# A change to a kernel

A Trainium2 kernel in raw Bass. Each change is traced through the code before it is run; then its result is given, and at the end why.

## The inputs

From the reference program:

~~~python
kernel_name = 'mk_macaron_d2_jaxref_r8_86cc9d'
~~~

The reference program's inputs, by name, type and shape:

~~~text
L0_attn_x: float32 [4, 1024, 128]
L0_attn_w_in: float32 [384, 128]
L0_attn_b_in: float32 [384]
L0_attn_w_out: float32 [128, 128]
L0_attn_b_out: float32 [128]
L0_ffn_gate_w: float32 [16, 128]
L0_ffn_gate_bias: float32 [16]
L0_ffn_w1: float32 [16, 64, 128]
L0_ffn_w2: float32 [16, 128, 64]
L0_ffn_w3: float32 [16, 64, 128]
L0_ffn_ws1: float32 [64, 128]
L0_ffn_ws2: float32 [128, 64]
L0_ffn_ws3: float32 [64, 128]
L1_attn_ln1_w: float32 [128]
L1_attn_ln1_b: float32 [128]
L1_attn_Wqk: float32 [32, 128]
L1_attn_bqk: float32 [32]
L1_attn_Wv: float32 [256, 128]
L1_attn_bv: float32 [256]
L1_attn_Wg: float32 [256, 128]
L1_attn_bg: float32 [256]
L1_attn_Wo: float32 [128, 256]
L1_attn_bo: float32 [128]
L1_attn_ln2_w: float32 [128]
L1_attn_ln2_b: float32 [128]
L1_attn_gamma: float32 [4, 32]
L1_attn_beta: float32 [4, 32]
L1_attn_pos_emb: float32 [65]
L1_ffn_router_w: float32 [8, 128]
L1_ffn_w_gate: float32 [8, 256, 128]
L1_ffn_w_up: float32 [8, 256, 128]
L1_ffn_w_down: float32 [8, 128, 256]
~~~

## The kernel

This version passes the check below. Parts that the changes do not touch are left out, as marked.

~~~python
from contextlib import ExitStack
import numpy as np
import concourse.bass as bass
from concourse import mybir
F32 = mybir.dt.float32
F32R = mybir.dt.float32r
BF16 = mybir.dt.bfloat16
ALU = mybir.AluOpType
ACT = mybir.ActivationFunctionType
AX = mybir.AxisListType
P = 128
D = 128
B, S = 4, 1024
T = B * S
NT = T // P
G = 512
NG = T // G
TG = G // P
# ... lines 19 to 23 left out
H, DH = 16, 8
HG = 4
SPAN = 64
QK, HV = 32, 256
NPOS = 33
# ... lines 29 to 31 left out
def pack_layout():
    at, lay = 0, {}
# ... lines 34 to 39 left out
def constants():
    lay, n = pack_layout()
    c = np.zeros((P, n), np.float32)
    def put(name):
        a, b = lay[name]
        return c[:, a:b]
# ... lines 46 to 57 left out
    qlow, klow = (r >= 8) & (r < 16), (r >= 16) & (r < 24)
# ... lines 59 to 68 left out
    put("cos")[:] = np.tile(np.cos(ang), (P // half, 1))
    put("sin")[:] = np.tile(np.concatenate([-np.sin(ang), np.sin(ang)]), (P // QK, 1))
# ... lines 71 to 75 left out
def phase_setup(nc, k, a, layer):
    first = layer == 0
    NC, NSEL = (C0, C0) if first else (C1, E1)
    lay, npack = pack_layout()
    with ExitStack() as ctx:
        def sb(name, shape, dt=F32):
            return ctx.enter_context(nc.sbuf_tensor(f"{name}{layer}", shape, dt))
        def sem(name):
            return ctx.enter_context(nc.semaphore(name))
        raw = sb("raw", [P, 3, NC * P])
# ... lines 86 to 88 left out
        def sem(name):
            return ctx.enter_context(nc.semaphore(f"setup{layer}_{name}"))
        consts_in, x_in, cleared, small_in = sem("consts_in"), sem("x_in"), sem("cleared"), sem("small_in")
        w_in = [sem(f"w_in{n}") for n in range(3)]
        turned, high_done, low_done = sem("turned"), sem("high_done"), sem("low_done")
# ... lines 94 to 167 left out
def phase_moe(nc, k, tag, layer, turn_no):
    first = layer == 0
    NC = C0 if first else C1
# ... lines 171 to 176 left out
    def rows(g):
        return (g - g0) * G
    with ExitStack() as ctx:
        def sem(name):
            if name not in k.moe_sems:
                k.moe_sems[name] = k.for_layer(nc.semaphore(f"moe{layer}_{name}"))
            return k.moe_sems[name]
        def sb(name, shape, dt=F32):
            return ctx.enter_context(nc.sbuf_tensor(f"{tag}_{name}", shape, dt))
# ... lines 186 to 201 left out
        xt_turned, xh_done, xl_done = sem("xt_turned"), sem("xh_done"), sem("xl_done")
# ... lines 203 to 221 left out
        def _(pe):
# ... lines 223 to 244 left out
            def up_and_gate(g, q, c):
# ... lines 246 to 249 left out
                ws = slice(c * P, (c + 1) * P)
# ... lines 251 to 264 left out
            def project(g, q, c):
                n = (q * NC + c) % 2
                ws = slice(c * P, (c + 1) * P)
# ... lines 268 to 311 left out
        def _(act):
# ... lines 313 to 338 left out
            def high(g, q, c):
# ... lines 340 to 376 left out
        def _(pool):
# ... lines 378 to 380 left out
            def low(g, q, c):
# ... lines 382 to 405 left out
        def _(dve):
            def stats(g, q):
# ... lines 408 to 410 left out
            def aggr(g, q):
# ... lines 412 to 417 left out
                dve.tensor_scalar(veps[:], mv[:, :, 1], EPS, None, ALU.add).then_inc(eps_done, 1)
            def norm(g, q):
# ... lines 420 to 424 left out
            def xl(g, q):
                dve.wait_ge(xh_done, g + 1)
# ... lines 427 to 429 left out
            def step(ins, g):
# ... lines 431 to 480 left out
            def r4(g, q):
                ins = dve.scalar_tensor_tensor(comb[:, :, 0:NE], mark[:, :, 0:NE], TAKEN, sig[:, :, 0:NE],
# ... lines 483 to 489 left out
                dve.tensor_tensor(cstack[:, :, 32:32 + NE].bitcast(F32R), comb[:, :, 0:NE],
                                  cstack[:, :, 0:NE], ALU.subtract).then_inc(route, 1)
                count[0] += 1
                assert count[0] == ROUTE, count[0]
            def add(g):
                dve.wait_ge(y_turned, g + 1)
                dve.scalar_tensor_tensor(k.x[:, bass.ds(rows(g), G)], misc, 0.5, k.x[:, bass.ds(rows(g), G)],
                                         ALU.mult, ALU.add).then_inc(y_added, 1)
            def scale(g, q, c):
# ... lines 499 to 502 left out
                dve.tensor_tensor(scl[:, n, :], sil[:, n, :], comb_ps[:, comb_bank(q, c), :], ALU.mult).then_inc(scaled, 1)
            def hide(g, q, c):
# ... lines 505 to 509 left out
                dve.tensor_tensor(hid[:, n, :], scl[:, n, :], up_ps[:, n, :], ALU.mult).then_inc(hidden, 1)
# ... lines 511 to 533 left out
                body(g0 + 2 * i, 0, True)
                body(g0 + 2 * i + 1, 1, True)
            body(g0 + NG - 2, 0, True)
            body(g0 + NG - 1, 1, False)
            add(g0 + NG - 1)
def phase_attention(nc, k, a):
    NB = S // P
    HALF = S // G
    SECTIONS = B * H // HG
    SCALE = float(np.float32(1.0 / np.sqrt(DH)))
    UNITS = [(qg, kb) for qg in range(HALF) for kb in range(TG * (qg + 1))]
    NU = len(UNITS)
# ... lines 546 to 556 stand in the diff
        qg, kb = UNITS[u]
        return G - max(0, kb - TG * qg) * P
    def order():
        weight = [columns(u) + P for u in range(NU)]
        begin = [sum(weight[:u]) / sum(weight) for u in range(NU)]
        def at(unit):
            return unit // NU + begin[unit % NU]
        timed = []
        def put(t, *entry):
            timed.append((t, len(timed), entry))
# ... lines 567 to 587 stand in the diff
                    put(at(g) + pair * weight[u] / sum(weight) / 2, "score", n, u, pair)
                if u in DIAG:
                    put(at(g) + weight[u] / sum(weight) / 2, "mask", n, u)
                put(at(g + 2) + 0.001, "pv", n, u)
            for qg in range(HALF):
                last = n * NU + TG * (qg + 1) * (qg + 2) // 2 - 1
                put(at(last + 2) + 0.002, "oevac", n, qg)
                put(at(last + 4) + 0.002, "ot", n, qg)
            if hg == HG - 1:
                for h in range(HALF):
                    put(n + 1.35 + 0.05 * h, "ont", b, h)
                    put(n + 1.5 + 0.05 * h, "wo", b, h)
        return [entry for _, _, entry in sorted(timed)]
    ORDER = order()
    SMALL = ("ln", "vt", "vtok", "proj", "max", "maxt", "ot", "ont", "wo")
    RING = 3
    SLOT = {}
    for entry in ORDER:
        if entry[0] in SMALL:
            SLOT[entry] = len(SLOT)
    with ExitStack() as ctx:
        def sb(name, shape, dt=F32):
# ... lines 610 to 697 stand in the diff
        def fill(pe, *entry):
            n = SLOT[entry]
            if n >= RING:
                pe.wait_ge(emptied[n % RING], n // RING)
            return ring[:, n % RING, :], filled[n % RING]
        def content(eng, *entry):
            n = SLOT[entry]
            eng.wait_ge(filled[n % RING], n // RING + 1)
            return ring[:, n % RING, :], emptied[n % RING]
        def drained(eng, *entry):
            n = SLOT[entry]
            eng.wait_ge(emptied[n % RING], n // RING + 1)
        def unit_of(n, u):
            return n * NU + u
        def walk(parts):
            for kind, *at in ORDER:
                if kind in parts:
                    parts[kind](*at)
        block = ctx.enter_context(nc.Block())
        @block.tensor
        def _(pe):
            def ln(b, h):
                bank, full = fill(pe, "ln", b, h)
                if h == 0:
                    pe.wait_ge(norm_done, b + 1)
                for t in range(TG):
                    mm = pe.transpose(bank[:, t * P:(t + 1) * P], xn[:, h * TG + t, :], k.ident)
                mm.then_inc(full, 1)
            def three(bank, full, wh, wl, h):
                cut = slice(h * G, (h + 1) * G)
                pe.matmul(bank, wh, xn_h[:, cut], start=True, stop=False)
                pe.matmul(bank, wh, xn_l[:, cut], start=False, stop=False)
                pe.matmul(bank, wl, xn_h[:, cut], start=False, stop=True).then_inc(full, 1)
# ... lines 731 to 757 stand in the diff
                        mm = pe.matmul(bank[:, at - P:at], ident_b[:], causal_b[:], start=False, stop=True,
                                       skip_group_check=True)
                mm.then_inc(full, 1)
            def maxt(n):
                bank, full = fill(pe, "maxt", n)
# ... lines 763 to 769 stand in the diff
                    pe.wait_ge(max_in, 32 * (n + 1))
# ... lines 771 to 779 stand in the diff
                b, hg = n // HG, n % HG
                qg, kb = UNITS[u]
                c = columns(u)
                if u in DIAG:
                    pe.wait_ge(masked, n * len(DIAG) + DIAG.index(u) + 1)
                else:
                    pe.wait_ge(exped, 2 * unit + 2)
                if kb == 0 and n + qg > 0:
                    pe.wait_ge(o_copied, HALF * n + qg)
                if u == 0 and hg == 0:
                    drained(pe, "vtok", b, HALF - 1)
                for j in range(HG):
                    at = (hg * HG + j) * VH
                    mm = pe.matmul(o_ps[32 * j:32 * j + 32, G - c:G], v_aug[:, b % 2, kb, at:at + 32],
                                   probs[:, unit % NPROB, j, 0:c], start=kb == 0, stop=kb == TG * (qg + 1) - 1,
                                   tile_position=(0, 32 * j), skip_group_check=True)
                mm.then_inc(attended, 1)
            def ot(n, qg):
                bank, full = fill(pe, "ot", n, qg)
                pe.wait_ge(o_copied, HALF * n + qg + 1)
                for t in range(TG):
                    mm = pe.transpose(bank[:, t * P:(t + 1) * P], o_sb[:, qg, t * P:(t + 1) * P], k.ident)
                mm.then_inc(full, 1)
            def ont(b, h):
                bank, full = fill(pe, "ont", b, h)
                drained(pe, "ot", b * HG + HG - 1, h)
                for t in range(TG):
                    mm = pe.transpose(bank[:, t * P:(t + 1) * P], o_tok[:, h * TG + t, :], k.ident)
                mm.then_inc(full, 1)
            def wo(b, h):
                bank, full = fill(pe, "wo", b, h)
                drained(pe, "ont", b, h)
                for t in range(TG):
                    mm = pe.matmul(bank[:, t * P:(t + 1) * P], on_t[:, (h * TG + t) * P:(h * TG + t + 1) * P], wo_t[:],
                                   start=True, stop=True, skip_group_check=True)
                mm.then_inc(full, 1)
            walk(dict(ln=ln, vt=vt, vtok=vtok, proj=proj, max=peak, maxt=maxt, score=score, pv=pv, ot=ot, ont=ont,
                      wo=wo))
        @block.scalar
        def _(act):
            def ln(b, h):
                bank, _ = content(act, "ln", b, h)
# ... lines 822 to 828 stand in the diff
                    act.wait_ge(attended, (b - 1) * HG * NU)
# ... lines 830 to 841 stand in the diff
                    act.wait_ge(max_in, 32 * n)
                act.activation(m_t[:], bank[0:2 * HG * NB, 0:P], ACT.Copy).then_inc(empty, 1)
            def score(n, u, pair):
                unit = unit_of(n, u)
                c = columns(u)
                if pair == 0 and unit >= NPROB:
                    act.wait_ge(attended, unit - NPROB + 1)
                act.wait_ge(scored, 2 * unit + pair + 1)
                act.activation(probs[:, unit % NPROB, 2 * pair:2 * pair + 2, 0:c], score_ps[:, pair, :, 0:c], ACT.Exp,
                               scale=SCALE).then_inc(exped, 1)
            def oevac(n, qg):
                act.wait_ge(attended, unit_of(n, (TG, NU)[qg]))
                if n > 0:
                    drained(act, "ot", n - 1, qg)
                act.activation(o_sb[:, qg, :], o_ps, ACT.Copy).then_inc(o_copied, 1)
            def ont(b, h):
                bank, empty = content(act, "ont", b, h)
                if b > 0:
                    drained(act, "wo", b - 1, h)
                act.activation(on_t[:, h * G:(h + 1) * G], bank, ACT.Copy).then_inc(empty, 1)
            walk(dict(ln=ln, vt=vt, vtok=vtok, proj=proj, maxt=maxt, score=score, oevac=oevac, ont=ont))
        @block.gpsimd
        def _(pool):
            def norm(b):
                pool.wait_ge(eps_done, b + 1)
                pool.tensor_tensor(rstd[:], veps[:], k.neghalf[:, 0:NB], ALU.pow).then_inc(rstd_done, 1)
                pool.wait_ge(rstd_done, b + 1)
                if b > 0:
                    drained(pool, "ln", b - 1, HALF - 1)
                for t in range(NB):
# ... lines 872 to 892 stand in the diff
                now = probs[:, unit % NPROB, :, 0:P]
                pool.affine_select(now, now, pattern=[[0, HG], [1, P]], base=0, channel_multiplier=-1,
                                   compare_op=ALU.is_ge, fill=0.0).then_inc(masked, 1)
            def wo(b, h):
                step = b * HALF + h
# ... lines 898 to 913 stand in the diff
            def stats(b):
                if b > 0:
                    dve.wait_ge(norm_done, b)
                for t in range(NB):
                    ins = dve.bn_stats(st[:, t, :], k.x[:, b * S + t * P:b * S + (t + 1) * P])
                ins.then_inc(stats_done, 1)
                dve.wait_ge(stats_done, b + 1)
                pause(dve, k)
                for t in range(NB):
                    ins = dve.bn_aggr(mv[:, t, :], st[:, t, :])
                ins.then_inc(aggr_done, 1)
                dve.wait_ge(aggr_done, b + 1)
                dve.tensor_scalar(veps[:], mv[:, :, 1], EPS, None, ALU.add).then_inc(eps_done, 1)
            def ln(b, h):
                bank, empty = content(dve, "ln", b, h)
# ... lines 929 to 934 stand in the diff
                    dve.wait_ge(neg_steps, 3 * n - 2)
                dve.tensor_reduce(mx[:, j, MAXTO[i]], bank.rearrange("p (n c) -> p n c", n=PARTS[i]), AX.X, ALU.max)\
                   .then_inc(empty, 1)
            def neg(n):
                for j in range(HG):
                    drained(dve, "max", n, j, len(MAXB) - 1)
                dve.tensor_reduce(nm[:].rearrange("p (j q o) -> p j o q", q=NB // 2, o=2),
                                  mx[:].rearrange("p j (o q s) -> p j o q s", o=2, s=4), AX.X, ALU.max, negate=True)\
                   .then_inc(neg_steps, 1)
                dve.wait_ge(neg_steps, 3 * n + 1)
                if n > 0:
                    drained(dve, "maxt", n - 1)
                dve.tensor_copy(mst[:, 0:HG * NB].bitcast(F32R), nm[:]).then_inc(neg_steps, 1)
# ... lines 948 to 950 left out
            def ot(n, qg):
                bank, empty = content(dve, "ot", n, qg)
                b, hg = n // HG, n % HG
                o = bank.rearrange("p (t j d) -> p t j d", j=HG, d=32)
                dve.reciprocal(rec[:, qg], o[:, :, :, DH:VH]).then_inc(rec_done, 1)
                dve.wait_ge(rec_done, HALF * n + qg + 1)
                if b > 0 and hg == 0:
                    drained(dve, "ont", b - 1, qg)
                dst = o_tok[:, qg * TG:(qg + 1) * TG, hg * 32:hg * 32 + 32].rearrange("p t (j d) -> p t j d", d=DH)
                dve.tensor_tensor(dst, o[:, :, :, 0:DH], rec[:, qg].broadcast_to([P, TG, HG, DH]), ALU.mult)\
                   .then_inc(empty, 1)
            def wo(b, h):
                bank, empty = content(dve, "wo", b, h)
                step = b * HALF + h
                dve.tensor_tensor(y[:], bank.rearrange("p (t d) -> p t d", d=D),
                                  bo[:].unsqueeze(1).broadcast_to([P, TG, D]), ALU.add).then_inc(empty, 1)
                drained(dve, "wo", b, h)
                if step > 0:
                    dve.wait_ge(x_added, step)
                dve.tensor_scalar(ypos[:], y[:], 0.0, None, ALU.max).then_inc(y_steps, 1)
# ... lines 971 to 977 stand in the diff
    EC = HV // P
    NBANK = 7
    BLOCKS = ((0, 0, 0), (0, 32, 1), (1, 0, 2), (1, 64, 3))
    FIRST = [(kind, r, 0) for r in range(2) for kind in ("stats", "norm")]
    BODY = [("ln", 0, h) for h in range(HALF)]
    BODY += [("proj", v, h) for h in range(HALF) for v in range(4)] + [("stats", 0, 1)]
    BODY += [("v", 0, t) for t in range(NB // 2)]
    BODY += [("gate", c, h) for c in range(EC) for h in range(HALF)]
    BODY += [("ktok", 0, h) for h in range(HALF)] + [("norm", 0, 1)] + [("att", 0, h) for h in range(HALF)]
    BODY += [("kv", 0, 0), ("stats", 1, 1)]
    BODY += [("out", c, 0) for c in range(EC)] + [("norm", 1, 1)] + [("out", c, 1) for c in range(EC)]
    BODY += [("y", 0, h) for h in range(HALF)] + [("tail", 0, 0)]
    SHARED = ("ln", "proj", "v", "gate", "ktok", "att", "out", "y")
    NBODY = sum(e[0] in SHARED for e in BODY)
    assert NBODY % NBANK == 0
    with ExitStack() as ctx:
        def sb(name, shape, dt=F32):
            return ctx.enter_context(nc.sbuf_tensor(f"gau_{name}", shape, dt))
        def sem(name):
            return ctx.enter_context(nc.semaphore(f"gau_{name}"))
        lay, _ = pack_layout()
        wqk_raw, wv_raw, wg_raw, wo_raw = (sb("wqk_raw", [P, P]), sb("wv_raw", [P, EC, P]), sb("wg_raw", [P, EC, P]),
                                           sb("wo_raw", [P, HV]))
        wqk_h, wqk_l = sb("wqk_h", [P, 4, P], F32R), sb("wqk_l", [P, 4, P], F32R)
        wv_h, wv_l = sb("wv_h", [P, HV], F32R), sb("wv_l", [P, HV], F32R)
# ... lines 1003 to 1006 left out
        bv_raw, bv_row, ones = sb("bv_raw", [1, HV]), sb("bv_row", [P, HV], F32R), sb("ones", [P, P], F32R)
        bo, ln2w, ln2b = sb("bo", [P, D]), sb("ln2w", [P, D]), sb("ln2b", [P, D])
        pos, dval = sb("pos", [P, NPOS]), sb("dval", [P, NPOS])
        rel, bias, picked = sb("rel", [P, P]), sb("bias", [P, P]), sb("picked", [P, P, NPOS])
# ... lines 1011 to 1016 left out
        stack = sb("stack", [P, 2, S])
# ... lines 1018 to 1026 left out
        w_in, p_in, zeroed, turned, high_done, rel_steps = (sem(s) for s in
# ... lines 1028 to 1030 left out
        with nc.Block() as block:
            @block.sync
            def _(sp):
                sp.wait_ge(zeroed, 1)
                sp.dma_start(wqk_raw[0:QK, :], a["L1_attn_Wqk"]).then_inc(w_in, 16)
                sp.dma_start(wv_raw[:], a["L1_attn_Wv"].rearrange("(c p) d -> p c d", p=P)).then_inc(w_in, 16)
                sp.dma_start(wg_raw[:], a["L1_attn_Wg"].rearrange("(c p) d -> p c d", p=P)).then_inc(w_in, 16)
                sp.dma_start(wo_raw[:], a["L1_attn_Wo"]).then_inc(w_in, 16)
                sp.dma_start(bv_raw[:], a["L1_attn_bv"].rearrange("(o n) -> o n", o=1)).then_inc(w_in, 16)
                for c in range(EC):
                    sp.dma_start(bg[:, c:c + 1], a["L1_attn_bg"][c * P:(c + 1) * P].rearrange("(n o) -> n o", o=1))\
                      .then_inc(w_in, 16)
                sp.dma_start(ln1w[:], a["L1_attn_ln1_w"].rearrange("(n o) -> n o", o=1)).then_inc(w_in, 16)
                sp.dma_start(ln1b[:], a["L1_attn_ln1_b"].rearrange("(n o) -> n o", o=1)).then_inc(w_in, 16)
                sp.dma_start(bo[:], a["L1_attn_bo"].partition_broadcast(P)).then_inc(w_in, 16)
                sp.dma_start(ln2w[:], a["L1_attn_ln2_w"].partition_broadcast(P)).then_inc(w_in, 16)
                sp.dma_start(ln2b[:], a["L1_attn_ln2_b"].partition_broadcast(P)).then_inc(w_in, 16)
                sp.dma_start(pos[:], a["L1_attn_pos_emb"][0:NPOS].partition_broadcast(P)).then_inc(w_in, 16)
                sp.dma_start(cos[:], a["consts"][:, slice(*lay["cos"])]).then_inc(w_in, 16)
                sp.dma_start(sin[:], a["consts"][:, slice(*lay["sin"])]).then_inc(w_in, 16)
                sp.dma_start(dval[:], a["consts"][:, slice(*lay["dval"])]).then_inc(w_in, 16)
            @block.scalar
            def _(act):
                act.wait_ge(zeroed, 1)
                n = 0
                for stk, row, which in BLOCKS:
                    for swap in range(2):
                        for c, name in enumerate(params):
                            src = a[name] if c == 0 else a[name][which]
# ... lines 1060 to 1065 left out
                act.wait_ge(turned, 1)
                src = shared[:, 0, 0:QK].rearrange("p (s n) -> p s n", n=half)
# ... lines 1068 to 1075 left out
                act.activation(wo_t[:], shared[:, 2, 0:HV], ACT.Copy).then_inc(high_done, 1)
                act.wait_ge(p_in, 16 * n)
            @block.gpsimd
            def _(pool):
# ... lines 1080 to 1083 left out
                pool.memset(bv_row[:].bitcast(F32), 0.0).then_inc(zeroed, 1)
# ... lines 1085 to 1087 left out
            def _(pe):
                pe.wait_ge(w_in, 16 * 16)
# ... lines 1090 to 1094 left out
                mm.then_inc(turned, 1)
            @block.vector
            def _(dve):
                dve.wait_ge(high_done, 1)
                src = shared[:, 0, 0:QK].rearrange("p (s n) -> p s n", n=half)
# ... lines 1100 to 1109 left out
                dve.wait_ge(w_in, 16 * 16)
                dve.tensor_copy(rel[:], k.const("outside")).then_inc(rel_steps, 1)
# ... lines 1112 to 1117 left out
                dve.tensor_reduce(bias[:], picked[:], AX.X, ALU.add).then_inc(rel_steps, 1)
                dve.wait_ge(rel_steps, 4)
                dve.tensor_tensor(rel[:], rel[:], bias[:], ALU.add).then_inc(rel_steps, 1)
        filled = [sem(f"filled{n}") for n in range(NBANK)]
        emptied = [sem(f"emptied{n}") for n in range(NBANK)]
        ln_steps, rstd_done, xt_done, x_h_done, x_l_done = (sem(s) for s in
            ("ln_steps", "rstd_done", "xt_done", "x_h_done", "x_l_done"))
        silu_done, rot = sem("silu_done"), sem("rot")
        kv_done, kv_out, att_steps = sem("kv_done"), sem("kv_out"), sem("att_steps")
        y_steps, rstd2_done = sem("y_steps"), sem("rstd2_done")
# ... lines 1128 to 1130 left out
        def walk(eng, parts):
            def run(entries, b):
                use = 0
                for kind, x, z in entries:
                    if kind in parts:
                        parts[kind](b, x, z, use)
                    if kind in SHARED:
                        use += 1
            run(FIRST, 0)
            with eng.Fori(0, B - 1) as b:
                run(BODY, b)
            run([e for e in BODY if e[0] not in ("stats", "norm")], B - 1)
        def use_of(b, use):
            return use % NBANK, use // NBANK + b * (NBODY // NBANK)
        def fill(pe, b, use):
            q, before = use_of(b, use)
            pe.wait_ge(emptied[q], before + 1)
            return shared[:, q, :], filled[q]
        def content(eng, b, use):
            q, before = use_of(b, use)
            eng.wait_ge(filled[q], before + 1)
            return shared[:, q, :], emptied[q]
# ... lines 1153 to 1157 left out
        def _(pe):
            def ln(b, _, h, use):
                bank, full = fill(pe, b, use)
# ... lines 1161 to 1163 left out
                mm.then_inc(full, 1)
            def three(bank, full, wh, wl, h):
                pe.matmul(bank, wh, x_h[:, h * G:(h + 1) * G], start=True, stop=False)
                pe.matmul(bank, wh, x_l[:, h * G:(h + 1) * G], start=False, stop=False)
                pe.matmul(bank, wl, x_h[:, h * G:(h + 1) * G], start=False, stop=True).then_inc(full, 1)
            def proj(b, v, h, use):
                bank, full = fill(pe, b, use)
                pe.wait_ge(x_l_done, HALF * b + h + 1)
                three(bank, full, wqk_h[:, v, :], wqk_l[:, v, :], h)
            def val(b, _, t2, use):
                bank, full = fill(pe, b, use)
# ... lines 1175 to 1182 left out
            def gates(b, c, h, use):
                bank, full = fill(pe, b, use)
                three(bank, full, wg_h[:, c * P:(c + 1) * P], wg_l[:, c * P:(c + 1) * P], h)
            def ktok(b, _, h, use):
                bank, full = fill(pe, b, use)
# ... lines 1188 to 1192 left out
            def attn(b, _, h, use):
                bank, full = fill(pe, b, use)
# ... lines 1195 to 1206 left out
            def out(b, c, h, use):
                bank, full = fill(pe, b, use)
# ... lines 1209 to 1217 left out
            def ys(b, _, h, use):
                bank, full = fill(pe, b, use)
# ... lines 1220 to 1229 left out
        def _(act):
            def ln(b, _, h, use):
                bank, empty = content(act, b, use)
# ... lines 1233 to 1236 left out
            def proj(b, v, h, use):
                bank, empty = content(act, b, use)
                act.wait_ge(rot, (HALF * 2 * b + 2 * h + v // 2) * ROT + 1 + v % 2)
                act.activation(act_s[:, v % 2, :], bank, ACT.Silu, bias=par[:, v, 0:1]).then_inc(empty, 1)
            def val(b, _, t2, use):
                bank, empty = content(act, b, use)
                act.activation(v_tok[:, 2 * t2:2 * t2 + 2, :], bank.rearrange("p (t e) -> p t e", t=2), ACT.Silu)\
                   .then_inc(empty, 1)
            def gates(b, c, h, use):
                bank, empty = content(act, b, use)
                act.activation(gate[:, c, h * G:(h + 1) * G], bank, ACT.Silu, bias=bg[:, c:c + 1]).then_inc(empty, 1)
            def ktok(b, _, h, use):
                bank, empty = content(act, b, use)
# ... lines 1250 to 1257 left out
        def _(pool):
            def norm(b, r, ahead, use):
# ... lines 1260 to 1267 left out
        def _(dve):
            def src(b, r, t):
                return k.x[:, bass.ds(b * S + t * P, P)] if r == 0 else xn[:, t, :]
            def stats(b, r, ahead, use):
# ... lines 1272 to 1282 left out
            def norm(b, r, ahead, use):
# ... lines 1284 to 1290 left out
            def ln(b, _, h, use):
# ... lines 1292 to 1294 left out
            def proj(b, v, h, use):
                base = (HALF * 2 * b + 2 * h + v // 2 + 1) * ROT
                was_read(dve, b, use)
                q = v % 2
                dve.tensor_scalar(head[:, q, :], act_s[:, q, :], par[:, v, 1:2], par[:, v, 2:3], ALU.mult, ALU.add)\
                   .then_inc(rot, 1)
                if q == 0:
                    return
                cut = slice(h * G, (h + 1) * G)
                dve.wait_ge(rot, base + 1)
                dve.tensor_tensor(turned_s[:, 0, :], head[:, 0, :], cos[:, cut], ALU.mult).then_inc(rot, 1)
                dve.wait_ge(rot, base + 2)
                dve.tensor_tensor(turned_s[:, 1, :], head[:, 1, :], sin[:, cut], ALU.mult).then_inc(rot, 1)
                dve.wait_ge(rot, base + 4)
                dve.tensor_tensor(stack[:, v // 2, cut], turned_s[:, 0, :], turned_s[:, 1, :], ALU.add).then_inc(rot, 1)
                dve.wait_ge(rot, base + 5)
            def attn(b, _, h, use):
                bank, empty = content(dve, b, use)
# ... lines 1313 to 1319 left out
            def out(b, c, h, use):
                bank, empty = content(dve, b, use)
                dve.tensor_tensor(mixed[:, h, c, :], bank, gate[:, c, h * G:(h + 1) * G], ALU.mult).then_inc(empty, 1)
            def ys(b, _, h, use):
                bank, empty = content(dve, b, use)
# ... lines 1325 to 1371 left out
def build(nc, a, out, phases=("ffn0a", "att", "ffn0b", "ffn1a", "gau", "ffn1b")):
    k = Core()
    lay, npack = pack_layout()
    with ExitStack() as ctx:
        def sb(name, shape, dt=F32):
            return ctx.enter_context(nc.sbuf_tensor(name, shape, dt))
        k.x = sb("x", [P, NT * D])
        k.pack = sb("pack", [P, lay["sel0"][0]])
        k.const = lambda name: k.pack[:, lay[name][0]:lay[name][1]]
        k.ident = k.const("ident")
# ... lines 1382 to 1386 left out
        for layer in range(2):
            with ExitStack() as own:
                NC, NSEL = (C0, C0) if layer == 0 else (C1, E1)
                def ws(name, n, dt=F32R):
                    return own.enter_context(nc.sbuf_tensor(f"{name}{layer}", [P, n * P], dt))
# ... lines 1392 to 1426 left out
~~~

## The check

Each version is built for the chip and then run in the instruction-level simulator with its race detector on. The run must end, and the outputs must be finite and agree with the reference within bounds. A version can fail by a data race, a semaphore race, a deadlock, NaN or inf, wrong values, a read of memory that it has not written, or a refusal by the build. The simulator fills memory that was never written with NaN and refuses most reads of bytes that still belong to an earlier tile.

## Change 1, to the kernel above

~~~diff
--- before.py
+++ after.py
@@ -546,11 +546,13 @@
     DIAG = [u for u, (qg, kb) in enumerate(UNITS) if kb >= TG * qg]
     NPROB = 4
     VH = DH + 1
-    MAXB = (((3, 0),), ((4, 0),), ((5, 0),), ((6, 0),), ((7, 0),), ((7, 1),),
-            ((0, 0), (2, 0)), ((4, 1), (6, 1)), ((1, 0), (5, 1)))
-    MAXTO = (slice(20, 21), slice(8, 9), slice(25, 26), slice(15, 16), slice(28, 29), slice(29, 30),
-             slice(3, 7), slice(11, 15), slice(16, 25, 8))
-    PARTS = (1, 1, 1, 1, 1, 1, 4, 4, 2)
+    MROW = 3 * HG * DH
+    MAXB = (((3, 0),), ((4, 0),), ((5, 0),), ((6, 0),), ((7, 0),), ((0, 0), (2, 0)),
+            ((7, 1),), ((4, 1), (6, 1)), ((1, 0), (5, 1)))
+    MAXTO = (slice(20, 21), slice(8, 9), slice(25, 26), slice(15, 16), slice(28, 29), slice(3, 7),
+             slice(29, 30), slice(11, 15), slice(16, 25, 8))
+    PARTS = (1, 1, 1, 1, 1, 4, 1, 4, 2)
+    HALF1 = next(i for i, parts in enumerate(MAXB) if any(c > 0 for _, c in parts))
     def width_of(t, c):
         return min(G, (t + 1) * P - c * G)
     def columns(u):
@@ -567,21 +569,22 @@
         for n in range(SECTIONS):
             b, hg = n // HG, n % HG
             if hg == 0:
-                put(n - 2.5, "stats", b)
-                put(n - 2.25, "norm", b)
+                put(n - 2.6, "stats", b)
+                put(n - 2.4, "norm", b)
                 for h in range(HALF):
-                    put(n - 2.0 + 0.02 * h, "ln", b, h)
-                    put(n - 1.93 + 0.02 * h, "vt", b, h)
-                    put(n - 1.86 + 0.02 * h, "vtok", b, h)
-            for w in range(2):
-                for h in range(HALF):
-                    put(n - 1.75 + 0.06 * w + 0.03 * h, "proj", n, w, h)
-                    put(n - 1.74 + 0.06 * w + 0.03 * h, "stack", n, w, h)
+                    put(n - 2.1 + 0.04 * h, "ln", b, h)
+                    put(n - 2.0 + 0.04 * h, "vt", b, h)
+                    for w in range(2):
+                        put(n - 1.85 + 0.1 * w + 0.05 * h, "proj", b, w, h)
+                    put(n - 1.6 + 0.05 * h, "vtok", b, h)
+            put(n - 1.55, "queries", n)
+            for h in range(HALF):
+                put(n - 1.34 + 0.34 * h, "keys", n, h)
             for i in range(len(MAXB)):
                 for j in range(HG):
-                    put(n - 1.25 + (i * HG + j) / (len(MAXB) * HG), "max", n, j, i)
-            put(n - 0.251, "neg", n)
-            put(n - 0.19, "maxt", n)
+                    put(n - 1.26 + 0.96 * (i * HG + j) / (len(MAXB) * HG), "max", n, j, i)
+            put(n - 0.3, "neg", n)
+            put(n - 0.25, "maxt", n)
             for u in range(NU):
                 g = n * NU + u
                 for pair in range(2):
@@ -610,88 +613,74 @@
             return ctx.enter_context(nc.sbuf_tensor(f"att_{name}", shape, dt))
         def sem(name):
             return ctx.enter_context(nc.semaphore(f"att_{name}"))
-        w_raw = sb("w_raw", [P, 4, D])
-        wqk_h, wqk_l = sb("wqk_h", [P, 2, H * 32], F32R), sb("wqk_l", [P, 2, H * 32], F32R)
-        wv_h, wv_l = sb("wv_h", [P, P], F32R), sb("wv_l", [P, P], F32R)
+        w_h, w_l = sb("w_h", [P, 3, P], F32R), sb("w_l", [P, 3, P], F32R)
         wo_t = sb("wo_t", [P, P])
-        b_stack, bqk = sb("b_stack", [2 * HG, P]), sb("bqk", [P, 2, HG])
-        bv, bo = sb("bv", [P, 1]), sb("bo", [P, D])
+        b_in, bo, ones = sb("b_in", [P, 3]), sb("bo", [P, D]), sb("ones", [2, S])
         ident_b, causal_b = sb("ident_b", [P, P], BF16), sb("causal_b", [P, P], BF16)
         st, mv, veps, rstd = sb("st", [P, NB, 6]), sb("mv", [P, NB, 2]), sb("veps", [P, NB]), sb("rstd", [P, NB])
         xn = sb("xn", [P, NB, D])
         xn_h, xn_l = sb("xn_h", [P, S], F32R), sb("xn_l", [P, S], F32R)
-        raw, signed, lowpart = sb("raw", [P, 2, S]), sb("signed", [P, 2, G], F32R), sb("lowpart", [P, 2, G])
-        q_st, k_st = sb("q_st", [P, HG, S], F32R), sb("k_st", [P, HG, S], F32R)
+        high, low = sb("high", [P, 2, S], F32R), sb("low", [P, 2, S], F32R)
+        q_st, k_pad = sb("q_st", [P, 3, S], F32R), sb("k_pad", [P, 2, HG, S], F32R)
         v_t, v_aug = sb("v_t", [P, S]), sb("v_aug", [P, 2, NB, H * VH + 32 - VH])
         mx, nm, mst = sb("mx", [P, HG, 4 * NB]), sb("nm", [P, HG * NB]), sb("mst", [P, 2 * HG * NB])
         m_t = sb("m_t", [2 * HG * NB, P])
         probs = sb("probs", [P, NPROB, HG, G])
         o_sb, rec, o_tok = sb("o_sb", [P, HALF, G]), sb("rec", [P, HALF, TG, HG, 1]), sb("o_tok", [P, NB, D])
-        on_t = sb("on_t", [P, S])
+        on_t, w_raw = v_t, probs[:, 0, 0, :].rearrange("p (w d) -> p w d", d=D)
         y, ypos = sb("y", [P, TG, D]), sb("ypos", [P, TG, D])
         score_ps = k.banks[:, 0:4, :].rearrange("p (n h) c -> p n h c", h=2)
         ring, o_ps = k.banks[:, 4:4 + RING, :], k.banks[:, 7, :]
-        w_in, turned, high_done, zeroed = (sem(s) for s in ("w_in", "turned", "high_done", "zeroed"))
+        w_in, turned, high_done, zeroed, ones_in = (sem(n) for n in ("w_in", "turned", "high_done", "zeroed", "ones_in"))
         with nc.Block() as block:
             @block.sync
             def _(sp):
                 sp.dma_start(w_raw[:, 0:3, :], a["L0_attn_w_in"].rearrange("(w r) d -> r w d", r=P)).then_inc(w_in, 16)
                 sp.dma_start(w_raw[:, 3, :], a["L0_attn_w_out"]).then_inc(w_in, 16)
-                sp.dma_start(bv[:], a["L0_attn_b_in"][2 * D:3 * D].rearrange("(n o) -> n o", o=1)).then_inc(w_in, 16)
+                for w in range(3):
+                    sp.dma_start(b_in[:, w:w + 1], a["L0_attn_b_in"][w * D:(w + 1) * D].rearrange("(n o) -> n o", o=1))\
+                      .then_inc(w_in, 16)
                 sp.dma_start(bo[:], a["L0_attn_b_out"].partition_broadcast(P)).then_inc(w_in, 16)
                 sp.wait_ge(zeroed, 1)
-                for r in range(3):
-                    sp.dma_start(b_stack[:].rearrange("p (j c) -> p j c", c=32)[:, :, r * DH:(r + 1) * DH],
-                                 a["L0_attn_b_in"][0:2 * D].rearrange("(g j d) -> g j d", j=HG, d=DH)).then_inc(w_in, 16)
+                for p in range(2):
+                    for j in range(HG):
+                        rows = slice(MROW + j, MROW + j + HG + 1, HG)
+                        sp.dma_start(k_pad[rows, p, j, :].bitcast(F32), ones[:]).then_inc(ones_in, 16)
+                sp.wait_ge(w_in, 16 * 6)
+                sp.wait_ge(ones_in, 16 * 2 * HG)
             @block.tensor
             def _(pe):
-                pe.wait_ge(w_in, 16 * 7)
-                pe.transpose(ring[:, 1, 0:2 * HG], b_stack[:], k.ident[0:2 * HG, 0:2 * HG])
+                pe.wait_ge(w_in, 16 * 6)
                 for w in range(4):
                     mm = pe.transpose(ring[:, 0, w * P:(w + 1) * P], w_raw[:, w, :], k.ident)
                 mm.then_inc(turned, 1)
             @block.gpsimd
             def _(pool):
-                pool.memset(b_stack[:], 0.0).then_inc(zeroed, 1)
-                pool.memset(wqk_h[:].bitcast(F32), 0.0)
-                pool.memset(wqk_l[:].bitcast(F32), 0.0).then_inc(zeroed, 1)
+                pool.memset(ones[:], 1.0)
+                pool.memset(k_pad[:].bitcast(F32), 0.0).then_inc(zeroed, 1)
                 pool.memset(v_aug[:], 0.0).then_inc(zeroed, 1)
                 pool.memset(mx[:], -3e38)
-                pool.wait_ge(zeroed, 3)
+                pool.wait_ge(zeroed, 2)
                 pool.memset(v_aug[:, :, :, 0:H * VH].rearrange("p n t (h d) -> p (n t) h d", d=VH)[:, :, :, DH:VH], 1.0)
             @block.scalar
             def _(act):
                 act.wait_ge(turned, 1)
-                act.wait_ge(zeroed, 2)
-                for w in range(2):
-                    src = ring[:, 0, w * P:(w + 1) * P].rearrange("p (h d) -> p h d", d=DH)
-                    for r in range(3):
-                        cut = slice(r * DH, (r + 1) * DH)
-                        act.activation(wqk_h[:, w, :].rearrange("p (h c) -> p h c", c=32)[:, :, cut], src, ACT.Copy)
-                act.activation(wv_h[:], ring[:, 0, 2 * P:3 * P], ACT.Copy)
+                act.activation(w_h[:], ring[:, 0, 0:3 * P].rearrange("p (w r) -> p w r", w=3), ACT.Copy)
                 act.activation(wo_t[:], ring[:, 0, 3 * P:4 * P], ACT.Copy).then_inc(high_done, 1)
             @block.vector
             def _(dve):
                 dve.tensor_copy(ident_b[:], k.ident)
                 dve.tensor_copy(causal_b[:], k.const("causal"))
-                dve.wait_ge(turned, 1)
-                dve.tensor_copy(bqk[:, 0, :], ring[:, 1, 0:HG])
-                dve.tensor_scalar(bqk[:, 1, :], ring[:, 1, HG:2 * HG], k.const("kone"), None, ALU.add)
                 dve.wait_ge(high_done, 1)
-                for w in range(2):
-                    src = ring[:, 0, w * P:(w + 1) * P].rearrange("p (h d) -> p h d", d=DH)
-                    wh = wqk_h[:, w, :].rearrange("p (h c) -> p h c", c=32)
-                    wl = wqk_l[:, w, :].rearrange("p (h c) -> p h c", c=32)
-                    for r in range(3):
-                        cut = slice(r * DH, (r + 1) * DH)
-                        dve.tensor_tensor(wl[:, :, cut], src, wh[:, :, cut].bitcast(F32), ALU.subtract)
-                dve.tensor_tensor(wv_l[:], ring[:, 0, 2 * P:3 * P], wv_h[:].bitcast(F32), ALU.subtract)
+                dve.tensor_tensor(w_l[:], ring[:, 0, 0:3 * P].rearrange("p (w r) -> p w r", w=3), w_h[:].bitcast(F32),
+                                  ALU.subtract)
         filled = [sem(f"filled{n}") for n in range(RING)]
         emptied = [sem(f"emptied{n}") for n in range(RING)]
         stats_done, aggr_done, eps_done, rstd_done, norm_done = (sem(s) for s in
             ("stats_done", "aggr_done", "eps_done", "rstd_done", "norm_done"))
-        xh_done, signed_done, stacked = sem("xh_done"), sem("signed_done"), sem("stacked")
+        xh_done, qk_high = sem("xh_done"), sem("qk_high")
         neg_steps, max_in = sem("neg_steps"), sem("max_in")
+        q_in, k_in = sem("q_in"), [sem(f"k_in{h}") for h in range(HALF)]
         scored, exped, masked = sem("scored"), sem("exped"), sem("masked")
         attended, o_copied = sem("attended"), sem("o_copied")
         rec_done, y_steps, x_added = sem("rec_done"), sem("y_steps"), sem("x_added")
@@ -731,27 +720,29 @@
             def vt(b, h):
                 bank, full = fill(pe, "vt", b, h)
                 drained(pe, "ln", b, h)
-                three(bank, full, wv_h[:], wv_l[:], h)
+                three(bank, full, w_h[:, 2, :], w_l[:, 2, :], h)
             def vtok(b, h):
                 bank, full = fill(pe, "vtok", b, h)
                 drained(pe, "vt", b, h)
                 for t in range(TG):
                     mm = pe.transpose(bank[:, t * P:(t + 1) * P], v_t[:, (h * TG + t) * P:(h * TG + t + 1) * P], k.ident)
                 mm.then_inc(full, 1)
-            def proj(n, w, h):
-                bank, full = fill(pe, "proj", n, w, h)
-                ws = slice(n % HG * P, (n % HG + 1) * P)
-                three(bank, full, wqk_h[:, w, ws], wqk_l[:, w, ws], h)
+            def proj(b, w, h):
+                bank, full = fill(pe, "proj", b, w, h)
+                three(bank, full, w_h[:, w, :], w_l[:, w, :], h)
             def peak(n, j, i):
                 bank, full = fill(pe, "max", n, j, i)
+                at = 0
                 if i == 0 and j == 0:
-                    pe.wait_ge(stacked, 4 * (n + 1))
-                rows, hg, at = slice(32 * j, 32 * j + 32), n % HG, 0
+                    pe.wait_ge(q_in, 16 * 4 * (n + 1))
+                    pe.wait_ge(k_in[0], 16 * 3 * HG * (n + 1))
+                if i == HALF1 and j == 0:
+                    pe.wait_ge(k_in[1], 16 * 3 * HG * (n + 1))
                 for t, c in MAXB[i]:
                     width = width_of(t, c)
                     diag = c == t // TG
-                    mm = pe.matmul(bank[:, at:at + width], q_st[rows, hg, t * P:(t + 1) * P],
-                                   k_st[rows, hg, c * G:c * G + width], start=True, stop=not diag,
+                    mm = pe.matmul(bank[:, at:at + width], q_st[:, n % 3, t * P:(t + 1) * P],
+                                   k_pad[:, n % 2, j, c * G:c * G + width], start=True, stop=not diag,
                                    skip_group_check=True)
                     at += width
                     if diag:
@@ -763,7 +754,6 @@
                 pe.wait_ge(neg_steps, 3 * n + 3)
                 pe.transpose(bank[0:2 * HG * NB, 0:P], mst[:], k.ident).then_inc(full, 1)
             def score(n, u, pair):
-                hg = n % HG
                 qg, kb = UNITS[u]
                 c = columns(u)
                 if u == 0 and pair == 0:
@@ -771,9 +761,8 @@
                 if unit_of(n, u) > 0:
                     pe.wait_ge(exped, 2 * unit_of(n, u) + pair - 1)
                 for h in range(2):
-                    rows = slice(32 * (2 * pair + h), 32 * (2 * pair + h) + 32)
-                    mm = pe.matmul(score_ps[:, pair, h, 0:c], k_st[rows, hg, kb * P:(kb + 1) * P],
-                                   q_st[rows, hg, (qg + 1) * G - c:(qg + 1) * G], start=True, stop=True)
+                    mm = pe.matmul(score_ps[:, pair, h, 0:c], k_pad[:, n % 2, 2 * pair + h, kb * P:(kb + 1) * P],
+                                   q_st[:, n % 3, (qg + 1) * G - c:(qg + 1) * G], start=True, stop=True)
                 mm.then_inc(scored, 1)
             def pv(n, u):
                 unit = unit_of(n, u)
@@ -822,7 +811,7 @@
                 act.activation(xn_h[:, h * G:(h + 1) * G], bank, ACT.Copy).then_inc(xh_done, 1)
             def vt(b, h):
                 bank, empty = content(act, "vt", b, h)
-                act.activation(v_t[:, h * G:(h + 1) * G], bank, ACT.Identity, bias=bv[:, 0:1]).then_inc(empty, 1)
+                act.activation(v_t[:, h * G:(h + 1) * G], bank, ACT.Identity, bias=b_in[:, 2:3]).then_inc(empty, 1)
             def vtok(b, h):
                 bank, empty = content(act, "vtok", b, h)
                 if b >= 2:
@@ -830,12 +819,13 @@
                 dst = v_aug[:, b % 2, h * TG:(h + 1) * TG, 0:H * VH].rearrange("p t (h d) -> p t h d", d=VH)
                 act.activation(dst[:, :, :, 0:DH], bank.rearrange("p (t h d) -> p t h d", h=H, d=DH), ACT.Copy)\
                    .then_inc(empty, 1)
-            def proj(n, w, h):
-                bank, empty = content(act, "proj", n, w, h)
-                if n > 0:
-                    act.wait_ge(stacked, 4 * (n - 1) + 2 * w + h + 1)
-                act.activation(raw[:, w, h * G:(h + 1) * G], bank, ACT.Identity,
-                               bias=bqk[:, w, n % HG:n % HG + 1]).then_inc(empty, 1)
+            def proj(b, w, h):
+                bank, _ = content(act, "proj", b, w, h)
+                cut = slice(h * G, (h + 1) * G)
+                if b > 0 and w == 0:
+                    act.wait_ge(q_in, 16 * 4 * HG * b)
+                    act.wait_ge(k_in[h], 16 * 3 * HG * HG * b)
+                act.activation(high[:, w, cut], bank, ACT.Identity, bias=b_in[:, w:w + 1]).then_inc(qk_high, 1)
             def maxt(n):
                 bank, empty = content(act, "maxt", n)
                 if n > 0:
@@ -872,21 +862,6 @@
                     ins = pool.tensor_scalar(xn[:, t, :], k.x[:, b * S + t * P:b * S + (t + 1) * P], mv[:, t, 0:1],
                                              rstd[:, t:t + 1], ALU.subtract, ALU.mult)
                 ins.then_inc(norm_done, 1)
-            def stack(n, w, h):
-                step = 4 * n + 2 * w + h
-                cut = slice(h * G, (h + 1) * G)
-                drained(pool, "proj", n, w, h)
-                if step >= 2:
-                    pool.wait_ge(stacked, step - 1)
-                pool.tensor_scalar(signed[:, h, :], raw[:, w, cut], k.const(("qsign", "ksign")[w]), None, ALU.mult)\
-                    .then_inc(signed_done, 1)
-                pool.tensor_scalar(lowpart[:, h, :], raw[:, w, cut], k.const(("qlow", "klow")[w]), None, ALU.mult)\
-                    .then_inc(signed_done, 1)
-                pool.wait_ge(signed_done, 2 * step + 2)
-                if n >= HG:
-                    pool.wait_ge(scored, 2 * unit_of(n - HG + 1, 0))
-                pool.tensor_tensor((q_st, k_st)[w][:, n % HG, cut], lowpart[:, h, :], signed[:, h, :].bitcast(F32),
-                                   ALU.add).then_inc(stacked, 1)
             def mask(n, u):
                 unit = unit_of(n, u)
                 pool.wait_ge(exped, 2 * unit + 2)
@@ -898,16 +873,39 @@
                 xs = k.x[:, b * S + h * G:b * S + (h + 1) * G]
                 pool.wait_ge(y_steps, 2 * step + 2)
                 pool.tensor_tensor(xs, xs, ypos[:].rearrange("p t d -> p (t d)"), ALU.add).then_inc(x_added, 1)
-            walk(dict(norm=norm, stack=stack, mask=mask, wo=wo))
+            walk(dict(norm=norm, mask=mask, wo=wo))
         @block.sync
         def _(sp):
             def maxt(n):
                 drained(sp, "maxt", n)
                 for part in range(2):
                     r = part * HG * NB
-                    sp.dma_start(q_st[24 + part:P:32, n % HG, :].bitcast(F32), m_t[r:r + HG * NB, :])\
+                    sp.dma_start(q_st[MROW + part * HG:MROW + (part + 1) * HG, n % 3, :].bitcast(F32), m_t[r:r + HG * NB, :])\
                       .then_inc(max_in, 16)
-            walk(dict(maxt=maxt))
+            def queries(n):
+                b, hg = n // HG, n % HG
+                for h in range(HALF):
+                    drained(sp, "proj", b, 0, h)
+                if n >= 3:
+                    sp.wait_ge(scored, 2 * unit_of(n - 2, 0))
+                own = slice(hg * 32, hg * 32 + 32)
+                for r, part in enumerate((high, low, high)):
+                    sp.dma_start(q_st[32 * r:32 * r + 32, n % 3, :].bitcast(F32), part[own, 0, :].bitcast(F32))\
+                      .then_inc(q_in, 16)
+                sp.dma_start(q_st[MROW:MROW + 2 * HG, n % 3, :].bitcast(F32), k_pad[DH:DH + 2 * HG, 0, 0, :].bitcast(F32))\
+                  .then_inc(q_in, 16)
+            def keys(n, h):
+                b, hg = n // HG, n % HG
+                drained(sp, "proj", b, 1, h)
+                if n >= 2:
+                    sp.wait_ge(scored, 2 * unit_of(n - 2, (NU - TG, NU)[h]))
+                cut = slice(h * G, (h + 1) * G)
+                for j in range(HG):
+                    own = slice((hg * HG + j) * DH, (hg * HG + j) * DH + DH)
+                    for r, part in enumerate((high, high, low)):
+                        sp.dma_start(k_pad[32 * r + j * DH:32 * r + (j + 1) * DH, n % 2, j, cut].bitcast(F32),
+                                     part[own, 1, cut].bitcast(F32)).then_inc(k_in[h], 16)
+            walk(dict(maxt=maxt, queries=queries, keys=keys))
             sp.wait_ge(max_in, 32 * SECTIONS)
         @block.vector
         def _(dve):
@@ -929,6 +927,12 @@
                 dve.wait_ge(xh_done, HALF * b + h + 1)
                 dve.tensor_tensor(xn_l[:, h * G:(h + 1) * G], bank, xn_h[:, h * G:(h + 1) * G].bitcast(F32),
                                   ALU.subtract).then_inc(empty, 1)
+            def proj(b, w, h):
+                bank, empty = content(dve, "proj", b, w, h)
+                cut = slice(h * G, (h + 1) * G)
+                dve.wait_ge(qk_high, 4 * b + 2 * w + h + 1)
+                dve.scalar_tensor_tensor(low[:, w, cut], bank, b_in[:, w:w + 1], high[:, w, cut].bitcast(F32),
+                                         ALU.add, ALU.subtract).then_inc(empty, 1)
             def peak(n, j, i):
                 bank, empty = content(dve, "max", n, j, i)
                 if n > 0 and i == 0 and j == 0:
@@ -971,7 +975,7 @@
                 dve.wait_ge(y_steps, 2 * step + 1)
                 dve.scalar_tensor_tensor(ypos[:], y[:], 0.0, ypos[:], ALU.min, ALU.add).then_inc(y_steps, 1)
                 dve.wait_ge(y_steps, 2 * step + 2)
-            walk(dict(stats=stats, ln=ln, max=peak, neg=neg, ot=ot, wo=wo))
+            walk(dict(stats=stats, ln=ln, proj=proj, max=peak, neg=neg, ot=ot, wo=wo))
 def phase_gated(nc, k, a):
     NB = S // P
     HALF = S // G
~~~

### Trace

1. Hunks in order.
 - Tables: new `MROW = 96`; `MAXB`, `MAXTO`, `PARTS` reordered; `HALF1`.
 - `order()`: `stack` removed, `proj` made per batch, `queries` and `keys` added.
 - Buffers: `w_h`, `w_l`, `b_in`, `ones`, `high`, `low`, `q_st [P,3,S]`, `k_pad [P,2,HG,S]`. `on_t` aliases `v_t`, and `w_raw` aliases `probs`. Setup loads, memsets and splits change.
 - Semaphores: `ones_in`, `qk_high`, `q_in`, `k_in[0..1]` in; `signed_done`, `stacked` out.
 - Tensor: `vt`, `proj`, `peak`, `score` use the new operands.
 - Scalar: `vt`, `proj`. Gpsimd: `stack` removed. Sync: `maxt` address, new `queries` and `keys`. Vector: new `proj`.

2. Tables. The reordered triples still match: `((0,0),(2,0))` with `slice(3,7)` and 4 parts (128+384=512 columns), and `((7,1),)` with `slice(29,30)` and 1 part. The first entry with c>0 is index 6, so `HALF1` is 6. Entries 0 to 5 use c=0 only, hence `k_in[0]` alone. This closes.

3. Setup. `w_raw` is 512 fp32 in `probs[:,0,0,:]`, viewed as four blocks of 128. The w_in DMAs are 2 + 3 + 1 = 6, which matches `16 * 6`. `ones_in` gets 2*HG = 8 DMAs, which matches `16 * 2 * HG`. The target rows `slice(96+j, 101+j, 4)` are two rows, 96+j and 100+j, matching `ones` [2,S]. SP waits `zeroed` 1, incremented by the `k_pad` memset, which follows the `ones` memset in the same gpsimd stream; each core finishes its share of the first before its share of the second. `probs` is next written by the first Exp, after the setup block. This closes.

4. Space. Removed or replaced: q_st and k_st 32 KiB, w_raw 2, wqk 8, wv 1, b_stack 0.5, raw 8, signed and lowpart 8, on_t 4, about 63.5 KiB. New: w_h and w_l 3, ones 4, high and low 16, q_st 12, k_pad 32, so 67 KiB. Growth is about 3.5 KiB. The layer weights depend on left-out constants, so no total can be formed.

5. Projection. Vector `proj` takes one PSUM input (`bank`) and one SBUF tensor (`high`), which is legal. It waits `qk_high` at 4b+2w+h+1; scheduled order w0h0, w0h1, w1h0, w1h1 gives 1, 2, 3, 4 for b=0. For b=1, ACT waits q_in 256 (four sections of 64) and k_in 192 (four of 48... the figure needs recomputing in step 6).

6. Correction: each `keys(n,h)` issues HG*3 = 12 DMAs of 16, so 192 per section, and ACT waits 16*3*4*4*1 = 768, four sections of 192. The last of these, `keys(3,1)`, stands at 2.0 and `proj(1,0,0)` at 2.15. `keys(3,1)` waits for the scores of section 1, which precede 2.0 on PE. No cycle there.

7. Does `keys(n,0)` deadlock or overwrite live keys? NU=12 and TG=4, so it waits `scored` 2*(12(n-2)+8). Weights give begin[8] = 4352/6144 = 0.708 and begin[7] = 0.604. Unit 7's pair 1 stands near n-1.34, before `peak(n)` at n-1.26. Units 8 to 11 are kb 4 to 7, columns 512 and up, so half 0 is free. `keys(n,1)` waits for all of section n-2, before the HALF1 peak at n-0.62. Slot reuse closes.

8. `on_t` over `v_t`: for b, `ont` stands at 4b+4.35 and `wo` at 4b+4.5. `vtok(b+1)` stands at 4b+2.4 and `vt(b+2)` at 4b+6. ACT reaches each write after a later `filled` increment from PE, and matmuls complete in order. This closes.

9. Who writes `q_st`? `queries` copies three parts to `q_st[32 * r:32 * r + 32, n % 3, :]`, r=0,1,2, which is rows 0 to 95. The fourth DMA writes `q_st[MROW:MROW + 2 * HG, ...]`, rows 96 to 103, from `k_pad[DH:DH + 2 * HG, 0, 0, :]`. Those source rows 8 to 15 are zero for j=0, since keys go to 0-7, 32-39 and 64-71. `maxt` writes 96:100 and 100:104. No printed line writes rows 104 to 127.

10. Who reads them? `peak` uses `q_st[:, n % 3, t * P:(t + 1) * P]` as its stationary operand, and `score` uses `q_st[:, n % 3, ...]` as its moving one. Both take all 128 partitions. Could a memset cover the rest? The setup gpsimd block clears `ones`, `k_pad`, `v_aug` and `mx`, not `q_st`. The left-out attention lines sit in the vector walk between `neg` and `ot`, next to the `mst` steps; they are unchanged, while in the old version `q_st` had every row written by `stack`. A `q_st` memset there would have had no purpose.

11. Do zeros in `k_pad` rows 104 to 127 make the read harmless? Only arithmetically, and only over finite bytes: 0 times NaN is NaN. The read itself is of bytes this tensor never received. They are either never-written memory or leftovers of a buffer from the preceding `ffn0a` phase, whose address the stack allocation may reuse. The first such read is `peak(0, 0, 0)`, t=3, slot 0, rows 104 to 127, columns 384 to 511. No schedule changes this.

12. `q_in` counting. `peak(0,0,0)` waits 64. SP runs `queries(0)` at -1.55, `keys(0,0)` at -1.34, `keys(0,1)` at -1.0 and `queries(1)` at -0.55. For n=1 the `n >= 3` wait is skipped, and `drained` on proj(0,0,h) is already met. Nothing holds `queries(1)` behind PE's wait. Its increments can help fill the 64, and the Trainium skill's DMA page warns that two DMAs in flight sharing one semaphore can satisfy a count early. `keys(1,0)` has the same shape against `k_in[0]` at 192. From n=3 on, the `scored` wait places PE beyond the earlier waits. This is a second, possible fault, of kind C.

13. `max_in`: `maxt(n)` zeros and maxima share rows 96 to 103; the zero DMA lands before `peak(n)` passes `q_in`, and `maxt` follows through `drained`. Apart from step 12's early count, this closes.

14. Ranking. The unwritten rows 104 to 127 of `q_st` are read by the first maximum matmul on every schedule. The shared-count race on `q_in` and `k_in` depends on how increments of sections 0 and 1 are judged. A NaN result would be a consequence of the first fault. The forecast is a refused read of memory not written under `q_st`, with the semaphore race as the nearest alternative.

Verdict before the run: it reads memory that it has not written, or goes out of bounds (chance of passing: 8 in 100).

### Result

The version read memory that it had not written, or went out of bounds.

~~~text
RuntimeError: Attempt to read data for sbuf tensor att_q_st (id: 67) accessed memory that's potentially conflicting with
  - ffn0a_hid_l (line 185, 
~~~

## Trying a fix

Steps 9 to 11 found this: the message, cut after `ffn0a_hid_l`, refuses a read of `att_q_st`, whose rows 104 to 127 have no writer. A memset must supply them. Step 12's early counts on `q_in` and `k_in` need SP to await earlier sections' increments.

~~~diff
--- before.py
+++ after.py
@@ -658,4 +658,5 @@
             def _(pool):
                 pool.memset(ones[:], 1.0)
+                pool.memset(q_st[MROW:P, :, :].bitcast(F32), 0.0)
                 pool.memset(k_pad[:].bitcast(F32), 0.0).then_inc(zeroed, 1)
                 pool.memset(v_aug[:], 0.0).then_inc(zeroed, 1)
@@ -889,4 +890,6 @@
                 if n >= 3:
                     sp.wait_ge(scored, 2 * unit_of(n - 2, 0))
+                if n > 0:
+                    sp.wait_ge(q_in, 16 * 4 * n)
                 own = slice(hg * 32, hg * 32 + 32)
                 for r, part in enumerate((high, low, high)):
@@ -900,4 +903,6 @@
                 if n >= 2:
                     sp.wait_ge(scored, 2 * unit_of(n - 2, (NU - TG, NU)[h]))
+                if n > 0:
+                    sp.wait_ge(k_in[h], 16 * 3 * HG * n)
                 cut = slice(h * G, (h + 1) * G)
                 for j in range(HG):
~~~

The memset gives all three slots of `q_st` finite zeros in rows 96 to 127 within the setup block; later DMAs rewrite only 96 to 103. The waits count 64 and 192 per section, all from DMAs SP has already issued, so they add no cycle and order each section's increments after those already counted. No space is added. A fault hidden behind the first read, in values or an untraced ordering, remains the main risk. Chance of passing: 80 in 100.

The patched version failed with a data race.

~~~text
RaceCondition: Serialization hazard (Pool instruction with Q7 core 0 writing SBUF partitions 96-111 then Pool instruction with Q7 core 6 writing SBUF partitions 96-111): the earlier instruction is Pool instruction #92 and engine Pool is only synchronized with Pool instructions through #90 when the current instruction issues; two Q7 cores both reading, or both writing, the same 16 SBUF partitions at the same time can corrupt data and hang the Pool engine (seen on trn2 hardware). Make the Pool engine wait for the earlier instruction's completion before it issues the current one.
Earlier instruction:
I-2696 :  PL Memset out=[dt.float32@att_q_st_set+294912:[[3072, 32], [1, 3072]]] mode=Const constant=0 
Current instruction:
I-2697 :  PL Memset out=[dt.float32@att_k_pad_set:[[8192, 128], [1, 8192]]] mode=Const constant=0  update:S[att_zeroed]++1
~~~

### A second try, on top of the first

The run shows that the first try's patch fell short: its memset of `q_st[MROW:P, :, :]` brought in a race of its own, which stops the run in setup, so neither the cure of the read nor the new waits are tested yet. The message names I-2696 and I-2697, both Pool memsets. Q7 cores are counted from the operand's start partition. I-2696 starts at partition 96, so core 0 writes partitions 96 to 111; I-2697 clears `k_pad` from partition 0, so core 6 writes those same partitions, with no wait between. A repair can give each partition the same core in both memsets, or put a wait or an explicit drain between them. Clearing all of `q_st` starts at partition 0, like the other setup memsets, and needs no semaphore or changed count.

~~~diff
--- before.py
+++ after.py
@@ -658,5 +658,5 @@
             def _(pool):
                 pool.memset(ones[:], 1.0)
-                pool.memset(q_st[MROW:P, :, :].bitcast(F32), 0.0)
+                pool.memset(q_st[:].bitcast(F32), 0.0)
                 pool.memset(k_pad[:].bitcast(F32), 0.0).then_inc(zeroed, 1)
                 pool.memset(v_aug[:], 0.0).then_inc(zeroed, 1)
~~~

Both large memsets now start at partition 0, so core 6 serves partitions 96 to 111 in each, and every other core likewise keeps its own 16. Rows 0 to 95 are rewritten by `queries` after the setup block. Rows 104 to 127 stay zero. No count and no space changes. The open risk is that the simulator now gets past setup for the first time with the new waits, where a hidden ordering or value fault could appear. Chance of passing: 80 in 100.

The patched version passed the check.

The run confirms that the patched version passes, and so that clearing all of `q_st` from partition 0 removes both the refused read and the Pool race; it was not run on a chip. The patch cures the fault. The two added waits were not tested alone. The first try asks for them in every section after the first, which is more than the code needs: only `queries(1)` and `keys(1, 0)` need one, since the later increments, and those of `keys(1, 1)`, are already ordered after the waits that do not count them. The first try's "A memset must supply them" is also too strict: cutting both matmuls' operands to the first 104 rows is another place to mend, which was not run.

## Why change 1 failed

The rule comes from the check's own text: a version can fail by a read of memory that it has not written, and most reads of bytes still belonging to an earlier tile are refused. The old `stack` protected the passing kernel, because its `tensor_tensor` wrote every partition of each slot it used.

On a chip, `k_pad` holds zeros in rows 104 to 127, so finite leftovers add nothing, while NaN or inf leftovers would spoil the sums. Whether all the old bytes are finite is not run and is not settled by the code.

The trace in hindsight. The forecast was right, and steps 9 to 11 decided it.

Step 5 is false in "k_in 192": the wait is 16·3·4·4·1 = 768, which step 6 supplies.

Step 4 forms no total, and step 10 only infers that the left-out vector lines hold no write of `q_st`; the message bears that out, and the run shows that the build found space.

Step 12's doubt was reached by no run without the added waits. By the code it is sound: the increments of `queries(1)` and `keys(1, 0)` are ordered neither after PE's waits for section 0 nor after the increments those waits count. `keys(1, 1)` is safe, since SP reaches it after `maxt(0)` and so after those waits. In the patched version SP first awaits the earlier sections' full counts, which removes the doubt.

To carry over. When a full-tile compute write is replaced by DMAs into row ranges, add up the rows written and compare them with the partitions each matmul reads; zeros in the other operand do not make an unwritten row acceptable to this check.
